# A change to a kernel

A Trainium2 kernel in raw Bass for eight cores. Each change is traced through the code before it is run; then its result is given, and at the end why.

## The inputs

From the reference program:

~~~python
kernel_name = 'mk_dlrm_tower_d1_rec_r8_9814b5'
~~~

The reference program's inputs, by name, type and shape, before any split over the cores:

~~~text
dense_ctx: float32 [2048, 16]
ids: int32 [2048, 40]
tbl_0: float32 [12500, 32]
tbl_1: float32 [1250, 32]
tbl_2: float32 [1000, 32]
tbl_3: float32 [12500, 32]
tbl_4: float32 [125000, 32]
tbl_5: float32 [125000, 32]
tbl_6: float32 [1000, 32]
tbl_7: float32 [125000, 32]
tbl_8: float32 [1250, 32]
tbl_9: float32 [1000, 32]
tbl_10: float32 [12500, 32]
tbl_11: float32 [1250, 32]
tbl_12: float32 [125000, 32]
tbl_13: float32 [12500, 32]
tbl_14: float32 [1250, 32]
tbl_15: float32 [1000, 32]
tbl_16: float32 [12500, 32]
tbl_17: float32 [12500, 32]
tbl_18: float32 [125000, 32]
tbl_19: float32 [12500, 32]
tbl_20: float32 [125000, 32]
tbl_21: float32 [1000, 32]
tbl_22: float32 [1000, 32]
tbl_23: float32 [1000, 32]
tbl_24: float32 [12500, 32]
tbl_25: float32 [12500, 32]
tbl_26: float32 [12500, 32]
tbl_27: float32 [1250, 32]
tbl_28: float32 [1000, 32]
tbl_29: float32 [1000, 32]
tbl_30: float32 [1000, 32]
tbl_31: float32 [12500, 32]
tbl_32: float32 [1000, 32]
tbl_33: float32 [1250, 32]
tbl_34: float32 [12500, 32]
tbl_35: float32 [1000, 32]
tbl_36: float32 [1000, 32]
tbl_37: float32 [1250, 32]
tbl_38: float32 [1000, 32]
tbl_39: float32 [12500, 32]
W_top1: float32 [796, 512]
b_top1: float32 [512]
W_top2: float32 [512, 256]
b_top2: float32 [256]
W_top3: float32 [256, 1]
L0_rec_W: float32 [780, 32, 32]
~~~

## The kernel

This version passes the check below. Lines that stand in the diff are not repeated here, as marked.

~~~python
# ... lines 1 to 3 stand in the diff
from concourse import mybir
from concourse.alu_op_type import AluOpType as ALU
F32 = mybir.dt.float32
I32 = mybir.dt.int32
ACT = mybir.ActivationFunctionType
CORES = 8
P = 128
FIELDS = 40
DIM = 32
PER = P // DIM
GROUPS = FIELDS // PER
BATCH = 2048
ROWS = BATCH // CORES
BT = ROWS // P
DENSE = 16
H1, H2 = 512, 256
M1, M2 = H1 // P, H2 // P
KIND = "HHGHGHGGGG"
HOT_AT = [n for n in range(GROUPS) if KIND[n] == "H"]
COLD_AT = [n for n in range(GROUPS) if KIND[n] == "G"]
HOT_GROUPS = len(HOT_AT)
SMALL = (2, 6, 9, 15, 21, 22, 23, 28, 29, 30, 32, 35, 36, 38, 1, 8, 11, 14, 27, 33)[:PER * HOT_GROUPS]
SMALL_ROWS = (1000,) * 14 + (1250,) * 6
HOT = len(SMALL)
GROUP_ROWS = [max(SMALL_ROWS[PER * g:PER * (g + 1)]) for g in range(HOT_GROUPS)]
LOW_BITS = [3 if rows <= 8 * P else 4 for rows in GROUP_ROWS]
LOW = [1 << bits for bits in LOW_BITS]
HIGH = [-(-rows // low) for rows, low in zip(GROUP_ROWS, LOW)]
PARTS = [low * DIM // P for low in LOW]
TABLE_COLS = [PER * low * DIM for low in LOW]
TABLE_AT = [sum(TABLE_COLS[:g]) for g in range(HOT_GROUPS + 1)]
COLD = tuple(f for f in range(FIELDS) if f not in SMALL)
ORDER = [0] * FIELDS
for _i, _n in enumerate(HOT_AT):
# ... lines 38 to 58 stand in the diff
UNITS = len(UNIT_LIST)
TWO_BLOCKS = 2 * P // (TILES * PER)
LAST = UNITS // TWO_BLOCKS * TWO_BLOCKS
ZBLOCKS = 2 * (UNITS // TWO_BLOCKS) + 1
SELS = P // (4 * PER)
assert UNITS - LAST == 2
def z_place(u, j):
    if u >= LAST:
        return ZBLOCKS - 1, DIM * j + PER * (u - LAST)
    r = u % TWO_BLOCKS
    return 2 * (u // TWO_BLOCKS) + j % 2, DIM * (2 * (r % 2) + j // 2) + PER * (r // 2)
FIRST_COL = []
_cols = 0
for _u in UNIT_LIST:
    if _u[0] == "quad":
        FIRST_COL.append(_cols if _u[2] == 0 else FIRST_COL[-1])
        _cols += 2 * P if _u[2] == 1 else 0
    else:
        FIRST_COL.append(_cols)
        _cols += TILES * P
W_COLS = _cols
PIECES = 3
def end_col(u):
    return FIRST_COL[u] + (2 if UNIT_LIST[u][0] == "quad" else TILES) * P
def tile_pairs(u):
    unit, out = UNIT_LIST[u], []
    for j in range(TILES):
        i, k = divmod(j, 2)
        if unit[0] == "quad":
            n, h = unit[1][k]
            q = 2 * unit[2] + i
            out.append((FIRST_COL[u] + P * k, [(q, PER * n + q, h, range(PER))]))
        elif unit[0] == "half":
# ... lines 92 to 99 stand in the diff
    if unit[0] == "quad":
        return max(n for n, _ in unit[1])
    return unit[1][0] if unit[0] == "half" else unit[1] + 1
PIECE_ENDS = []
for _p in range(PIECES):
    _want = W_COLS * (_p + 1) // PIECES
    PIECE_ENDS.append(min((end_col(u) for u in range(UNITS) if end_col(u) >= _want), default=W_COLS))
PIECE_ENDS[-1] = W_COLS
PIECE_OF = [min(p for p in range(PIECES) if PIECE_ENDS[p] >= end_col(u)) for u in range(UNITS)]
T_RING = 3
# ... lines 110 to 188 stand in the diff
DRAINS = [x for x in ORDERED if x[0] in ("drain_hot", "drain_units")]
DRAIN_OF = {}
for _i, _x in enumerate(DRAINS):
    if _x[0] == "drain_hot":
        DRAIN_OF[PRODUCT_OF["hot", _x[2], _x[3]]] = _i
    else:
        DRAIN_OF[PRODUCT_OF["unit", _x[1]]] = DRAIN_OF[PRODUCT_OF["unit", _x[1] + 1]] = _i
DRAIN_OF_UNITS = {x[1]: i for i, x in enumerate(DRAINS) if x[0] == "drain_units"}
DRAIN_NUMBER = {x[1:]: i for i, x in enumerate(DRAINS)}
ZOUTS = [x[1] for x in ORDERED if x[0] == "zout"]
# ... lines 199 to 204 stand in the diff
        def sb(name, shape, dt=F32):
            return ctx.enter_context(nc.sbuf_tensor(name, shape, dt))
        def ps(name, shape):
            return ctx.enter_context(nc.psum_tensor(name, shape, F32))
        def sem(name):
            return ctx.enter_context(nc.semaphore(name))
        idx = sb("idx", [P, BT, FIELDS], I32)
        low = sb("low", [P, HOT_GROUPS, PER * ROWS], I32)
        high = sb("high", [P, PER * ROWS], I32)
        one_hots = sb("one_hots", [P, 2, PER, ROWS])
        consts_sb = sb("consts_sb", [P, CONSTS])
        table = sb("table", [P, TABLE_AT[-1]])
        gathered = sb("gathered", [P, len(COLD_AT), BT, P])
        emb = sb("emb", [P, GROUPS, ROWS])
        w_sb = sb("w_sb", [P, W_COLS])
        prod = sb("prod", [P, PROD_RING, TILES, ROWS])
        z = sb("z", [P, ZBLOCKS, ROWS])
        dense_sb = sb("dense_sb", [DENSE, ROWS + H1])
        dense, w1_dense = dense_sb[:, 0:ROWS], dense_sb[:, ROWS:]
        middle_sb = sb("middle_sb", [P, len(LATE), ROWS])
        w1_sb = sb("w1_sb", [P, ZBLOCKS, H1])
        w2_sb = sb("w2_sb", [P, M1, H2])
        h1 = sb("h1", [P, M1, ROWS])
        h2 = sb("h2", [P, M2, ROWS])
        y = sb("y_sb", [1, ROWS])
        blank = sb("blank", [P, ROWS])
        blank2 = sb("blank2", [P, 1])
        pause = sb("pause", [P, PAUSE])
        ident = consts_sb[:, IDENT:IDENT + P]
        sel = consts_sb[:, SEL:SEL + SELS * DIM].rearrange("p (r m) -> p r m", r=SELS)
        fold = consts_sb[:, FOLD:FOLD + DIM]
        row_number = consts_sb[:, ROW:ROW + 1]
        low_number = consts_sb[:, LOWS:LOWS + max(PARTS)]
        b1_sb = consts_sb[:, B1:B1 + M1]
        b2_sb = consts_sb[:, B2:B2 + M2]
        w3_sb = consts_sb[:, W3:W3 + M2]
        t_ps = ps("t_ps", [P, T_RING, TILES, ROWS])
        h1_ps = ps("h1_ps", [P, M1 - len(LATE), ROWS])
        z_ps = ps("z_ps", [P, 2, ROWS])
        idx_loaded = sem("idx_loaded")
        hot_loaded = [sem(f"hot_loaded{g}") for g in range(HOT_GROUPS)]
        consts_loaded = sem("consts_loaded")
        table_loaded = [sem(f"table_loaded{g}") for g in range(HOT_GROUPS)]
        dense_loaded = sem("dense_loaded")
        w_loaded = [sem(f"w_loaded{p}") for p in range(PIECES)]
        w1_loaded = sem("w1_loaded")
        w2_loaded = sem("w2_loaded")
        gather_done = [sem(f"gather_done{i}") for i in range(len(COLD_AT))]
        paused = sem("paused")
        blank_ready = sem("blank_ready")
        low_ready = sem("low_ready")
        high_ready = sem("high_ready")
        hot_ready = sem("hot_ready")
        t_ready = sem("t_ready")
        p_ready = sem("p_ready")
        drained = sem("drained")
        turned = sem("turned")
        emb_ready = sem("emb_ready")
        z_out = sem("z_out")
        middle_ready = sem("middle_ready")
        middle_out = sem("middle_out")
        h1_ready = sem("h1_ready")
        late_ready = sem("late_ready")
        b1_ready = sem("b1_ready")
        a1_ready = sem("a1_ready")
        h2_ready = sem("h2_ready")
        a2_ready = sem("a2_ready")
        y_ready = sem("y_ready")
        y_copied = sem("y_copied")
        y_stored = sem("y_stored")
        block = ctx.enter_context(nc.Block())
        @block.sync
        def _(sp):
            def load_hot(g):
                own = slice(TABLE_AT[g], TABLE_AT[g + 1])
                sp.dma_start(low[:, g, :], hot_ids[g:g + 1, :].broadcast_to([P, PER * ROWS])).then_inc(hot_loaded[g], 16)
                if g == 0:
                    sp.dma_start(consts_sb[:, :], consts).then_inc(consts_loaded, 16)
                sp.dma_start(table[0:HIGH[g], own], hot_tables[0:HIGH[g], own]).then_inc(table_loaded[g], 16)
            def load_weights(p):
                first = PIECE_ENDS[p - 1] if p else 0
                sp.dma_start(w_sb[:, first:PIECE_ENDS[p]], weights[:, first:PIECE_ENDS[p]]).then_inc(w_loaded[p], 16)
            sp.dma_start(idx[:, :, :], ids).then_inc(idx_loaded, 16)
            load_hot(0)
            load_hot(1)
            load_weights(0)
            for g in range(2, HOT_GROUPS):
                load_hot(g)
            load_weights(1)
            sp.dma_start(dense_sb[:, :], dense_w).then_inc(dense_loaded, 16)
            sp.dma_start(w1_sb[:, :, :], w1).then_inc(w1_loaded, 16)
            load_weights(2)
            sp.dma_start(w2_sb[:, :, :], w2).then_inc(w2_loaded, 16)
        @block.gpsimd
        def _(pool):
            pool.wait_ge(idx_loaded, 16)
            for i, n in enumerate(COLD_AT):
                for q in range(PER):
                    k = PER * n + q
                    for t in range(BT):
                        nc.gpsimd.indirect_dma_start(
                            gathered[:, i, t, DIM * q:DIM * (q + 1)], None, tables[ORDER[k]],
                            bass.IndirectOffsetOnAxis(ap=idx[:, t, k:k + 1], axis=0),
                        ).then_inc(gather_done[i], 16)
                        before = BT * (PER * i + q) + t
                        if before:
                            pool.wait_ge(paused, before)
                        nc.gpsimd.memset(pause[:, :], 0.0).then_inc(paused, 1)
        @block.tensor
        def _(pe):
            def warm():
                pe.wait_ge(blank_ready, 1)
                for _ in range(WARM):
                    nc.tensor.matmul(z_ps[:, 0, :], blank[:, 0:P], blank[:, :], start=True, stop=True)
            def slot_free(s):
                if s < T_RING:
                    return
                what = SLOTS[s - T_RING]
                if what[0] == "turn":
                    pe.wait_ge(emb_ready, what[1] + 1)
                elif what[0] == "middle":
                    pe.wait_ge(middle_out, 1)
                else:
                    pe.wait_ge(p_ready, PRODUCT_OF[what] + 1)
            def fill_hot(s):
                _, g, part = SLOTS[s]
                slot_free(s)
                if part == 0:
                    pe.wait_ge(table_loaded[g], 16)
                    pe.wait_ge(hot_ready, g + 1)
                for q in range(PER):
                    col = TABLE_AT[g] + LOW[g] * DIM * q + P * part
                    last = nc.tensor.matmul(t_ps[:, s % T_RING, q, :], table[0:HIGH[g], col:col + P],
                                            one_hots[0:HIGH[g], g % 2, q, :], start=True, stop=True)
                last.then_inc(t_ready, 1)
            def drain_hot(s, g, part):
                i = PRODUCT_OF["hot", g, part]
                if part == 0:
                    slot_free(s)
                if (g, part) == (0, 0):
                    pe.wait_ge(consts_loaded, 16)
                pe.wait_ge(p_ready, i + 1)
                for q in range(PER):
                    last = nc.tensor.matmul(t_ps[DIM * q:DIM * (q + 1), s % T_RING, 0, :], fold,
                                            prod[:, i % PROD_RING, q, :], start=(part == 0), stop=(part == PARTS[g] - 1))
                last.then_inc(drained, 1)
            def turn(s, n):
                i = COLD_AT.index(n)
                slot_free(s)
                pe.wait_ge(gather_done[i], 16 * PER * BT)
                for t in range(BT):
                    last = nc.tensor.transpose(t_ps[:, s % T_RING, 0, P * t:P * (t + 1)], gathered[:, i, t, :], ident)
                last.then_inc(turned, 1)
# ... lines 358 to 391 stand in the diff
                    pe.wait_ge(z_out, u // TWO_BLOCKS)
                pe.wait_ge(p_ready, i[1] + 1)
                if u < LAST:
                    r = u % TWO_BLOCKS // 2
                    for c in range(4):
                        last = nc.tensor.matmul(z_ps[DIM * c:DIM * (c + 1), :, :], sel[:, r, :],
                                                prod[:, i[c // 2] % PROD_RING, 2 * (c % 2):2 * (c % 2) + 2, :],
                                                start=(r == 0), stop=(r == SELS - 1))
                else:
                    for r in range(2):
                        for j in range(TILES):
# ... lines 403 to 455 stand in the diff
                    last = nc.tensor.matmul(t_ps[0:1, s3 % T_RING, 0, :], w3_sb[:, k:k + 1], h2[:, k, :],
                                            start=(k == 0), stop=(k == M2 - 1))
                last.then_inc(y_ready, 1)
            for step, *a in ORDERED:
                if step == "warm":
                    warm()
                elif step == "fill_hot":
                    fill_hot(*a)
                elif step == "drain_hot":
# ... lines 465 to 482 stand in the diff
        def _(act):
            def emb_out(s, n):
                done = nc.scalar.copy(emb[:, n, :], t_ps[:, s % T_RING, 0, :])
                if KIND[n] == "H":
                    done._wait_ge(drained, DRAIN_NUMBER[s, HOT_AT.index(n), PARTS[HOT_AT.index(n)] - 1] + 1)
                else:
                    done._wait_ge(turned, COLD_AT.index(n) + 1)
                done.then_inc(emb_ready, 1)
            def zout(blocks):
                u = TWO_BLOCKS * (blocks[0] // 2 + 1) - 2 if len(blocks) == 2 else LAST
                n = len(blocks)
# ... lines 494 to 505 stand in the diff
                for m in range(M2):
                    done = nc.scalar.activation(h2[:, m, :], t_ps[:, s2 % T_RING, 2 * m, :], ACT.Relu,
                                                bias=b2_sb[:, m:m + 1])
                    done._wait_ge(h2_ready, m + 1)
                    done.then_inc(a2_ready, 1)
                done = nc.scalar.copy(y[0:1, :], t_ps[0:1, s3 % T_RING, 0, :])
                done._wait_ge(y_ready, 1)
                done.then_inc(y_copied, 1)
                act.wait_ge(y_copied, 1)
                act.dma_start(out, y[0:1, :]).then_inc(y_stored, 16)
            act.wait_ge(blank_ready, 1)
            nc.scalar.activation(blank2[:, :], blank[:, 0:1], ACT.Relu)
            act.wait_ge(consts_loaded, 16)
            for step, *a in ORDERED:
                if step == "out":
# ... lines 521 to 528 stand in the diff
        @block.vector
        def _(dve):
            def one_hot(g):
                if g >= 1:
                    dve.wait_ge(hot_ready, g)
                dve.wait_ge(hot_loaded[g], 16)
                nc.vector.tensor_scalar(high[:, :], low[:, g, :], LOW_BITS[g], None,
                                        ALU.logical_shift_right).then_inc(high_ready, 1)
                dve.wait_ge(high_ready, g + 1)
                nc.vector.tensor_scalar(low[:, g, :], low[:, g, :], LOW[g] - 1, None,
                                        ALU.bitwise_and).then_inc(low_ready, 1)
                if g == 0:
                    dve.wait_ge(consts_loaded, 16)
                if g >= 2:
                    dve.wait_ge(t_ready, PRODUCT_OF["hot", g - 2, PARTS[g - 2] - 1] + 1)
                nc.vector.tensor_scalar(one_hots[0:HIGH[g], g % 2, :, :].rearrange("p q b -> p (q b)"),
                                        high[0:HIGH[g], :], row_number[0:HIGH[g]], None, ALU.is_equal).then_inc(hot_ready, 1)
            def product(i):
                what, s = PRODUCTS[i], PRODUCT_SLOT[i]
                if what[0] == "hot":
                    done = product_hot(i, s, *what[1:])
                else:
                    done = product_unit(i, s, what[1])
                done._wait_ge(t_ready, i + 1)
                done.then_inc(p_ready, 1)
            def product_hot(i, s, g, part):
                if part == 0:
                    dve.wait_ge(low_ready, g + 1)
                return nc.vector.scalar_tensor_tensor(prod[:, i % PROD_RING, :, :].rearrange("p q b -> p (q b)"), low[:, g, :],
                                                      low_number[:, part:part + 1],
                                                      t_ps[:, s % T_RING, :, :].rearrange("p q b -> p (q b)"),
                                                      ALU.is_equal, ALU.mult)
            def product_unit(i, s, u):
                unit = UNIT_LIST[u]
                result, first = (x.rearrange("p (i k) b -> p i k b", i=2) for x in
                                 (prod[:, i % PROD_RING, :, :], t_ps[:, s % T_RING, :, :]))
                if unit[0] == "quad":
                    h, g = (x[1] for x in unit[1])
                    second = emb[:, h:g + 1:max(g - h, 1), :].unsqueeze(1)
# ... lines 568 to 574 stand in the diff
                    done = nc.vector.tensor_scalar(h1[:, m, :], t_ps[:, s % T_RING, i, :], b1_sb[:, m:m + 1], 0.0,
                                                   ALU.add, ALU.max)
                    done._wait_ge(late_ready, 1)
                    done.then_inc(b1_ready, 1)
            nc.vector.memset(blank[:, :], 0.0).then_inc(blank_ready, 1)
            for step, *a in ORDERED:
                if step == "one_hot":
# ... lines 582 to 594 stand in the diff
ROW = FOLD + DIM
LOWS = ROW + 1
B1 = LOWS + max(PARTS)
B2 = B1 + M1
W3 = B2 + M2
CONSTS = W3 + M2 + 3
def pair_number(i, j):
    return i * FIELDS - i * (i + 1) // 2 + (j - i - 1)
def pair_of(first, second):
    return pair_number(min(first, second), max(first, second)), first > second
def build(shapes):
    nc = bass.Bass("TRN2", target_bir_lowering=False)
    aps = {k: nc.dram_tensor(k, shape, mybir.dt.from_np(dtype), kind="ExternalInput").ap()
           for k, (shape, dtype) in shapes.items()}
    out = nc.dram_tensor("y", (1, ROWS), F32, kind="ExternalOutput").ap()
    tower(nc, aps["ids"], aps["hot_ids"], aps["consts"], aps["hot_tables"], aps["dense_w"],
          {f: aps[f"tbl_{f}"] for f in COLD}, aps["weights"], aps["w1"], aps["w2"], out)
    return nc
def kernel(**inputs):
    from concourse.bass_utils import run_bass_kernel_spmd
    a = {k: np.asarray(v) for k, v in inputs.items()}
    pairs = a["L0_rec_W"]
    turned = pairs.transpose(0, 2, 1)
    weights = np.zeros((PER, DIM, W_COLS // DIM, DIM), np.float32)
    w1 = np.zeros((P, ZBLOCKS, H1), np.float32)
    for u in range(UNITS):
        for j, (col, fields) in enumerate(tile_pairs(u)):
            block, row = z_place(u, j)
            for q, field, h, places in fields:
                for p in places:
                    k, is_turned = pair_of(ORDER[field], ORDER[PER * h + p])
                    weights[q, :, col // DIM + p, :] = turned[k] if is_turned else pairs[k]
                    w1[row + p, block] = a["W_top1"][k]
    consts = np.zeros((P, CONSTS), np.float32)
    consts[np.arange(P), IDENT + np.arange(P)] = 1.0
    for r in range(SELS):
        for p in range(PER):
            consts[DIM * p:DIM * (p + 1), SEL + DIM * r + PER * r + p] = 1.0
    consts[np.arange(P), FOLD + np.arange(P) % DIM] = 1.0
    consts[:, ROW] = np.arange(P)
    for part in range(max(PARTS)):
        consts[:, LOWS + part] = P // DIM * part + np.arange(P) // DIM
    consts[:, B1:B1 + M1] = a["b_top1"].reshape(M1, P).T
    consts[:, B2:B2 + M2] = a["b_top2"].reshape(M2, P).T
    consts[:, W3:W3 + M2] = a["W_top3"].reshape(M2, P).T
    hot_tables = np.zeros((P, TABLE_AT[-1]), np.float32)
    for i, f in enumerate(SMALL):
        g, q = divmod(i, PER)
        rows = np.zeros((HIGH[g] * LOW[g], DIM), np.float32)
        rows[:SMALL_ROWS[i]] = a[f"tbl_{f}"]
        col = TABLE_AT[g] + LOW[g] * DIM * q
        hot_tables[:HIGH[g], col:col + LOW[g] * DIM] = rows.reshape(HIGH[g], LOW[g] * DIM)
    shared = {
        "weights": weights.reshape(P, W_COLS),
        "w1": w1,
        "consts": consts,
        "hot_tables": hot_tables,
        "w2": np.ascontiguousarray(a["W_top2"].reshape(M1, P, H2).transpose(1, 0, 2)),
    }
    for f in COLD:
        shared[f"tbl_{f}"] = np.ascontiguousarray(a[f"tbl_{f}"])
    ids = a["ids"][:, list(ORDER)].reshape(CORES, BT, P, FIELDS).transpose(0, 2, 1, 3)
    hot_ids = a["ids"][:, list(SMALL)].reshape(CORES, ROWS, HOT_GROUPS, PER).transpose(0, 2, 3, 1)
    hot_ids = hot_ids.reshape(CORES, HOT_GROUPS, PER * ROWS)
    dense_t = a["dense_ctx"].reshape(CORES, ROWS, DENSE).transpose(0, 2, 1)
    dense_w = [np.concatenate([dense_t[c], a["W_top1"][-DENSE:]], axis=1) for c in range(CORES)]
    maps = [{**shared, "ids": np.ascontiguousarray(ids[c]), "hot_ids": np.ascontiguousarray(hot_ids[c]),
             "dense_w": np.ascontiguousarray(dense_w[c])}
            for c in range(CORES)]
    nc = build({k: (v.shape, v.dtype) for k, v in maps[0].items()})
    r = run_bass_kernel_spmd(nc, maps, core_ids=list(range(CORES)))
    return np.concatenate([r.results[c]["y"].reshape(ROWS, 1) for c in range(CORES)])
~~~

## The check

Each version is built for the chip and then run in the instruction-level simulator with its race detector on. The run must end, and the outputs must be finite and agree with the reference within bounds. A version can fail by a data race, a semaphore race, a deadlock, NaN or inf, wrong values, a read of memory that it has not written, or a refusal by the build. The simulator fills memory that was never written with NaN and refuses most reads of bytes that still belong to an earlier tile.

## Change 1, to the kernel above

~~~diff
--- before.py
+++ after.py
@@ -1,3 +1,4 @@
+import math
 from contextlib import ExitStack
 import numpy as np
 import concourse.bass as bass
@@ -38,21 +39,23 @@
     ORDER[PER * _n:PER * (_n + 1)] = SMALL[PER * _i:PER * (_i + 1)]
 for _i, _n in enumerate(COLD_AT):
     ORDER[PER * _n:PER * (_n + 1)] = COLD[PER * _i:PER * (_i + 1)]
-DIAGONAL = (((0, (1, 2)), (2, (3,)), (3, (0,))), ((1, (2, 3)),))
+DIAGONAL = (((0, (1, 2)), (1, (3,))), ((2, (1, 3)), (3, (0,))))
 TILES = 4
 def all_units():
     halves = [(n, h) for n in range(GROUPS) for h in range(n)]
     at = [[] for _ in range(GROUPS)]
-    waiting = []
+    waiting, diagonals = [], []
     for n in range(GROUPS):
         waiting += [(m, h) for m, h in halves if m == n]
         while len(waiting) > 1:
             two = sorted((waiting.pop(0), waiting.pop(0)), key=lambda x: x[1])
             at[n] += [("quad", two, 0), ("quad", two, 1)]
         if n % 2:
-            at[n].append(("diagonal", n - 1))
-    for half in waiting:
-        at[GROUPS - 1].append(("half", half))
+            diagonals.append(("diagonal", n - 1))
+        if len(diagonals) == 2:
+            at[n] += diagonals
+            diagonals = []
+    at[GROUPS - 1] += diagonals + [("half", half) for half in waiting]
     return at
 UNITS_AT = all_units()
 UNIT_LIST = [u for us in UNITS_AT for u in us]
@@ -92,8 +95,8 @@
             n, h = unit[1]
             out.append((FIRST_COL[u] + P * j, [(j, PER * n + j, h, range(PER))]))
         else:
-            n = unit[1] + i
-            out.append((FIRST_COL[u] + P * j, [(q, PER * n + q, n, places) for q, places in DIAGONAL[k]]))
+            n = unit[1] + k
+            out.append((FIRST_COL[u] + P * j, [(q, PER * n + q, n, places) for q, places in DIAGONAL[i]]))
     return out
 def last_group(u):
     unit = UNIT_LIST[u]
@@ -110,79 +113,164 @@
 PROD_RING = 8
 WARM = 8
 PAUSE = 240
-LATE = (2, 3)
+EARLY, LATE = (0, 1), (2, 3)
 MIDDLE = 4
-LAYER2_ORDER = (0, 2, 1, 3)
+HOT_IDS_AT = (15, 38, 64, 77)
+TABLES_AT = (34, 42, 67, 93)
+WEIGHTS_AT = (77, 105, 128)
+LAYER1_AT = 130
+GATHER_AT, GATHER_STEP = 17, 27
+START = 17
+MATMUL_TO_OTHER, TO_MATMUL = 0.6, 0.45
+ONE_HOT, PRODUCT, COPY, COPY2 = 5.1, 2.7, 1.2, 1.6
+class Plan:
+    def __init__(self):
+        self.order = [("warm",)]
+        self.slots = []
+        self.free = [0.0] * T_RING
+        self.pe, self.dve, self.act = START, 0.0, 0.0
+        self.emb = []
+        self.one_hot = []
+        self.filled = [0] * HOT_GROUPS
+        self.folded = [0] * HOT_GROUPS
+        self.hot_product = {}
+        self.fold_slot = {}
+        self.unit = 0
+        self.undrained = []
+        self.z_at = {}
+        self.z_free = 0.0
+        self.middle_out = None
+        layer1 = [("middle", k, m) for k in ("dense", *range(MIDDLE)) for m in LATE]
+        layer1 += [("early", k, m) for k in ("dense", *range(ZBLOCKS - 1)) for m in EARLY]
+        layer1 += [("late", k, m) for k in ("middle", *range(MIDDLE, ZBLOCKS - 1)) for m in LATE]
+        layer1 += [(kind, ZBLOCKS - 1, m) for kind, ms in (("early", EARLY), ("late", LATE)) for m in ms]
+        self.layer1 = layer1
+    def slot(self, *what):
+        self.slots.append(what)
+        return len(self.slots) - 1
+    def slot_at(self, ahead=0):
+        return max(self.free[(len(self.slots) + i) % T_RING] for i in range(ahead + 1))
+    def one_hots_before(self, time):
+        while len(self.one_hot) < HOT_GROUPS:
+            g = len(self.one_hot)
+            if g >= 2 and self.filled[g - 2] < PARTS[g - 2]:
+                return
+            start = max(self.dve, HOT_IDS_AT[g])
+            if start + ONE_HOT > time:
+                return
+            self.dve = start + ONE_HOT
+            self.one_hot.append(self.dve)
+            self.order.append(("one_hot", g))
+    def product(self, s):
+        self.dve = max(self.dve, self.pe + MATMUL_TO_OTHER) + PRODUCT
+        self.free[s % T_RING] = self.dve
+        return self.dve
+    def copied(self, length):
+        self.act = max(self.act, self.pe + MATMUL_TO_OTHER) + length
+        return self.act
+    def could_start(self):
+        out = []
+        hot = next((g for g in range(HOT_GROUPS) if self.folded[g] < PARTS[g]), None)
+        n = len(self.emb)
+        if hot is not None and HOT_AT[hot] == n:
+            filled, folded = self.filled[hot], self.folded[hot]
+            if filled < PARTS[hot] and filled - folded < 2:
+                self.one_hots_before(math.inf)
+                out.append((max(self.slot_at(), TABLES_AT[hot], self.one_hot[hot]), 1, ("fill_hot", hot, filled)))
+            if filled > folded and (folded or filled > 1):
+                ready = self.hot_product[hot, folded]
+                out.append((ready if folded else max(ready, self.slot_at()), 1, ("drain_hot", hot, folded)))
+        elif n < GROUPS:
+            i = COLD_AT.index(n)
+            out.append((max(self.slot_at(), GATHER_AT + GATHER_STEP * (i + 1)), 1, ("turn", n)))
+        u = self.unit
+        if u < UNITS and max(last_group(u), last_group(u + 1)) < n and len(self.undrained) < 2:
+            out.append((max(self.slot_at(1), self.emb[last_group(u)], self.emb[last_group(u + 1)],
+                            WEIGHTS_AT[PIECE_OF[u + 1]]), 0, ("fill_two", u)))
+        if self.undrained:
+            u, ready = self.undrained[0]
+            out.append((ready if u % TWO_BLOCKS else max(ready, self.z_free), 2, ("drain_units", u)))
+        if self.layer1:
+            kind, k, m = self.layer1[0]
+            ready = LAYER1_AT if k == "dense" else self.slot_at() if k == "middle" else self.z_at.get(k)
+            if kind == "early" and k == "dense":
+                ready = max(ready, self.middle_out)
+            if ready is not None and (k != "middle" or u == UNITS):
+                out.append((max(ready, LAYER1_AT), 3, ("layer1", kind, k, m)))
+        return [(max(self.pe, ready + TO_MATMUL), rank, step) for ready, rank, step in out if ready < math.inf]
+    def choose(self):
+        steps = self.could_start()
+        if not steps:
+            return None
+        first = min(steps, key=lambda x: (round(2 * x[0]), x[1]))
+        others = [x for x in steps if x[1] < 3]
+        if first[1] == 3 and others and first[0] + 1 > min(x[0] for x in others) + 0.7:
+            first = min(others, key=lambda x: (round(2 * x[0]), x[1]))
+        return first
+    def take(self, start, step):
+        kind, *a = step
+        if kind == "fill_hot":
+            g, part = a
+            self.one_hots_before(start + 4)
+            s = self.slot("hot", g, part)
+            self.pe = start + 4
+            self.order.append(("fill_hot", s))
+            self.hot_product[g, part] = self.product(s)
+            self.filled[g] += 1
+        elif kind == "drain_hot":
+            g, part = a
+            if part == 0:
+                self.fold_slot[g] = self.slot("turn", HOT_AT[g])
+                self.free[self.fold_slot[g] % T_RING] = math.inf
+            s = self.fold_slot[g]
+            self.pe = start + 1
+            self.order.append(("drain_hot", s, g, part))
+            self.folded[g] += 1
+            if self.folded[g] == PARTS[g]:
+                self.free[s % T_RING] = self.copied(COPY)
+                self.emb.append(self.act)
+                self.order.append(("out", s, HOT_AT[g]))
+        elif kind == "turn":
+            s = self.slot("turn", a[0])
+            self.pe = start + 1.4
+            self.free[s % T_RING] = self.copied(COPY)
+            self.emb.append(self.act)
+            self.order += [("turn", s, a[0]), ("out", s, a[0])]
+        elif kind == "fill_two":
+            u = a[0]
+            length = 2 if UNIT_LIST[u][0] == "quad" else 4
+            self.one_hots_before(start + length)
+            self.pe = start + length
+            s = [self.slot("unit", u), self.slot("unit", u + 1)]
+            self.order.append(("fill_two", s, u))
+            self.product(s[0])
+            self.undrained.append((u, self.product(s[1])))
+            self.unit += 2
+        elif kind == "drain_units":
+            u = self.undrained.pop(0)[0]
+            self.pe = start + 2
+            self.order.append(("drain_units", u))
+            if (u + 2) % TWO_BLOCKS == 0 or u + 2 == UNITS:
+                blocks = sorted({z_place(u, j)[0] for j in range(TILES)})
+                self.order.append(("zout", blocks))
+                self.z_free = self.copied(COPY2)
+                self.z_at.update({k: self.z_free for k in blocks})
+        else:
+            self.layer1.pop(0)
+            self.pe = start + 1
+            if a[1:] == ["middle", LATE[0]]:
+                self.slot("late")
+            self.order.append(step)
+            if a == ["middle", MIDDLE - 1, LATE[-1]]:
+                self.order.append(("middle_out",))
+                self.middle_out = self.copied(COPY2)
 def steps():
-    order = [("warm",), ("one_hot", 0), ("one_hot", 1)]
-    slots = []
-    products = []
-    waiting = []
-    layer1 = []
-    def slot(*what):
-        slots.append(what)
-        if what[0] in ("hot", "unit"):
-            products.append(what)
-        return len(slots) - 1
-    def drain_two():
-        u = waiting.pop(0)
-        waiting.pop(0)
-        order.append(("drain_units", u))
-        if (u + 2) % TWO_BLOCKS == 0 or u + 2 == UNITS:
-            blocks = sorted({z_place(u, j)[0] for j in range(TILES)})
-            order.append(("zout", blocks))
-            layer1.extend([("rest",)] + [("layer1", k, m) for k in blocks for m in range(M1) if m not in LATE])
-    def piece_of_layer1():
-        if layer1:
-            order.append(layer1.pop(0))
-    unit = 0
-    for n in range(GROUPS):
-        if KIND[n] == "H":
-            g = HOT_AT.index(n)
-            while len(waiting) > 1:
-                drain_two()
-            order += [("fill_hot", slot("hot", g, 0)), ("fill_hot", slot("hot", g, 1))]
-            s = slot("turn", n)
-            for part in range(PARTS[g]):
-                order.append(("drain_hot", s, g, part))
-                if part + 2 < PARTS[g]:
-                    order.append(("fill_hot", slot("hot", g, part + 2)))
-            order.append(("out", s, n))
-            if g + 2 < HOT_GROUPS:
-                order.append(("one_hot", g + 2))
-        else:
-            if n == GROUPS - 1:
-                order.append(("middle", slot("middle")))
-            s = slot("turn", n)
-            order += [("turn", s, n), ("out", s, n)]
-        if n + 1 < GROUPS and KIND[n + 1] == "H" and n < 1:
-            continue
-        ready = [u for m in range(n + 1) for u in range(UNITS) if u >= unit and UNIT_LIST[u] in UNITS_AT[m]]
-        while ready:
-            if UNIT_LIST[ready[0]][0] == "quad":
-                two = [ready.pop(0), ready.pop(0)]
-                order.append(("fill_two", [slot("unit", u) for u in two], two))
-            else:
-                two = [ready.pop(0)]
-                order.append(("fill_one", slot("unit", two[0]), two[0]))
-            unit += len(two)
-            while len(waiting) > 1:
-                drain_two()
-            piece_of_layer1()
-            piece_of_layer1()
-            waiting.extend(two)
-    while len(waiting) > 1:
-        drain_two()
-    last_ones = [x for x in layer1 if x != ("rest",)]
-    early = [x for x in last_ones if x[1] < ZBLOCKS - 1]
-    order[-2:-2] = early
-    order += last_ones[len(early):]
-    late = slot("late")
-    before_last = next(i for i, x in enumerate(order) if x == ("zout", [ZBLOCKS - 1])) - 1
-    order[before_last:before_last] = [("late_layer1", late, k, m) for k in range(MIDDLE, ZBLOCKS - 1) for m in LATE]
-    order += [("late_layer1", late, ZBLOCKS - 1, m) for m in LATE]
-    order.append(("layers23", slot("layer2"), slot("layer3")))
-    return order, slots, products
+    plan = Plan()
+    while (step := plan.choose()) is not None:
+        plan.take(step[0], step[2])
+    assert plan.unit == UNITS and not plan.undrained and not plan.layer1
+    plan.order.append(("layers23", plan.slot("layer2"), plan.slot("layer3")))
+    return plan.order, plan.slots, [what for what in plan.slots if what[0] in ("hot", "unit")]
 ORDERED, SLOTS, PRODUCTS = steps()
 PRODUCT_OF = {what: i for i, what in enumerate(PRODUCTS)}
 PRODUCT_SLOT = [SLOTS.index(what) for what in PRODUCTS]
@@ -199,6 +287,9 @@
 ZOUT_OF = {k: i for i, ks in enumerate(ZOUTS) for k in ks}
 assert [x[2] for x in ORDERED if x[0] == "out"] == list(range(GROUPS))
 FIRST_OF_GROUP = [u for u in range(UNITS) if last_group(u) > max([last_group(v) for v in range(u)], default=-1)]
+LATE_SLOT = SLOTS.index(("late",))
+_layer1 = [x[1:] for x in ORDERED if x[0] == "layer1" and x[2] not in ("dense", "middle")]
+FIRST_OF_Z = [x for i, x in enumerate(_layer1) if ZOUT_OF[x[1]] not in [ZOUT_OF[y[1]] for y in _layer1[:i]]]
 FIRST_OF_PIECE = [u for u in range(UNITS) if PIECE_OF[u] not in [PIECE_OF[v] for v in range(u)]]
 def tower(nc, ids, hot_ids, consts, hot_tables, dense_w, tables, weights, w1, w2, out):
     with ExitStack() as ctx:
@@ -358,34 +449,37 @@
             def tile(s, u, j):
                 col, fields = tile_pairs(u)[j]
                 q, f = fields[0][:2]
-                rows = slice(DIM * q, DIM * (q + 1)) if UNIT_LIST[u][0] == "quad" else slice(0, P)
-                return nc.tensor.matmul(t_ps[:, s % T_RING, j, :], w_sb[rows, col:col + P],
-                                        emb[rows, f // PER, :], start=True, stop=True)
+                rows = slice(DIM * q, DIM * (q + 1))
+                if UNIT_LIST[u][0] != "quad":
+                    rows = slice(P // 2 * (q // 2), P // 2 * (q // 2 + 1))
+                return nc.tensor.matmul(t_ps[:, s % T_RING, j, :], w_sb[rows, col:col + P], emb[rows, f // PER, :],
+                                        start=True, stop=True)
             def unit_ready(u):
                 if u in FIRST_OF_PIECE:
                     pe.wait_ge(w_loaded[PIECE_OF[u]], 16)
                 if u in FIRST_OF_GROUP:
                     pe.wait_ge(emb_ready, last_group(u) + 1)
-            def fill_one(s, u):
+            def fill_two(s, u):
                 unit_ready(u)
-                slot_free(s)
-                for j in range(TILES):
-                    last = tile(s, u, j)
-                last.then_inc(t_ready, 1)
-            def fill_two(s, u):
-                unit_ready(u[0])
-                unit_ready(u[1])
-                if s[0] >= T_RING and not SLOTS[s[0] - T_RING][0] == SLOTS[s[1] - T_RING][0] == "unit":
+                unit_ready(u + 1)
+                if s[0] >= T_RING and not {SLOTS[i - T_RING][0] for i in s} <= {"unit", "hot"}:
                     slot_free(s[0])
                 slot_free(s[1])
-                tile(s[0], u[0], 0)
-                tile(s[0], u[0], 2)
-                tile(s[1], u[1], 0)
-                tile(s[1], u[1], 2)
-                tile(s[0], u[0], 1)
-                tile(s[0], u[0], 3).then_inc(t_ready, 1)
-                tile(s[1], u[1], 1)
-                tile(s[1], u[1], 3).then_inc(t_ready, 1)
+                if UNIT_LIST[u][0] == "quad":
+                    tile(s[0], u, 0)
+                    tile(s[0], u, 2)
+                    tile(s[1], u + 1, 0)
+                    tile(s[1], u + 1, 2)
+                    tile(s[0], u, 1)
+                    tile(s[0], u, 3).then_inc(t_ready, 1)
+                    tile(s[1], u + 1, 1)
+                    tile(s[1], u + 1, 3).then_inc(t_ready, 1)
+                else:
+                    for i in range(2):
+                        tile(s[i], u + i, 0)
+                        tile(s[i], u + i, 2)
+                        tile(s[i], u + i, 1)
+                        tile(s[i], u + i, 3).then_inc(t_ready, 1)
             def drain_units(u):
                 i = PRODUCT_OF["unit", u], PRODUCT_OF["unit", u + 1]
                 if u % TWO_BLOCKS == 0 and u:
@@ -403,53 +497,45 @@
                             last = nc.tensor.matmul(z_ps[DIM * j:DIM * (j + 1), 0, :], sel[:, r, :],
                                                     prod[:, i[r] % PROD_RING, j, :], start=(r == 0), stop=(r == 1))
                 last.then_inc(drained, 1)
-            def layer1(k, m):
-                if m == 0:
-                    pe.wait_ge(z_out, ZOUT_OF[k] + 1)
-                if (k, m) == (0, 0):
+            def layer1(kind, k, m):
+                i = m % len(LATE)
+                into = t_ps[:, LATE_SLOT % T_RING, i, :] if kind == "late" else h1_ps[:, i, :]
+                if (kind, k, i) == ("middle", "dense", 0):
                     pe.wait_ge(w1_loaded, 16)
                     pe.wait_ge(dense_loaded, 16)
-                    for i in range(M1 - len(LATE)):
-                        nc.tensor.matmul(h1_ps[:, i, :], w1_dense[:, P * i:P * (i + 1)], dense,
-                                         start=(i == 0), stop=False, skip_group_check=True)
-                last = nc.tensor.matmul(h1_ps[:, m, :], w1_sb[:, k, P * m:P * (m + 1)], z[:, k, :],
-                                        start=False, stop=(k == ZBLOCKS - 1), skip_group_check=True)
-                if k == ZBLOCKS - 1 and m == M1 - len(LATE) - 1:
-                    last.then_inc(h1_ready, 1)
-            def middle(s):
-                slot_free(s)
-                for i, m in enumerate(LATE):
-                    nc.tensor.matmul(t_ps[:, s % T_RING, i, :], w1_dense[:, P * m:P * (m + 1)], dense,
-                                     start=(i == 0), stop=False, skip_group_check=True)
-                for k in range(MIDDLE):
-                    for i, m in enumerate(LATE):
-                        last = nc.tensor.matmul(t_ps[:, s % T_RING, i, :], w1_sb[:, k, P * m:P * (m + 1)], z[:, k, :],
-                                                start=False, stop=(k == MIDDLE - 1), skip_group_check=True)
-                last.then_inc(middle_ready, 1)
-            def late_layer1(s, k, m):
-                i = LATE.index(m)
-                if (k, i) == (MIDDLE, 0):
-                    slot_free(s)
-                    for j in range(len(LATE)):
-                        nc.tensor.matmul(t_ps[:, s % T_RING, j, :], ident, middle_sb[:, j, :],
-                                         start=(j == 0), stop=False, skip_group_check=True)
-                last = nc.tensor.matmul(t_ps[:, s % T_RING, i, :], w1_sb[:, k, P * m:P * (m + 1)], z[:, k, :],
-                                        start=False, stop=(k == ZBLOCKS - 1), skip_group_check=True)
-                if (k, m) == (ZBLOCKS - 1, LATE[-1]):
-                    last.then_inc(late_ready, 1)
+                if (kind, k, i) == ("early", "dense", 0):
+                    pe.wait_ge(middle_out, 1)
+                if (k, i) == ("middle", 0):
+                    slot_free(LATE_SLOT)
+                if k == "dense":
+                    pair = w1_dense[:, P * m:P * (m + 1)], dense
+                elif k == "middle":
+                    pair = ident, middle_sb[:, i, :]
+                else:
+                    pair = w1_sb[:, k, P * m:P * (m + 1)], z[:, k, :]
+                    if (kind, k, m) in FIRST_OF_Z:
+                        pe.wait_ge(z_out, ZOUT_OF[k] + 1)
+                done = nc.tensor.matmul(into, *pair, start=(k in ("dense", "middle") and i == 0),
+                                        stop=(k == (MIDDLE if kind == "middle" else ZBLOCKS) - 1), skip_group_check=True)
+                if (kind, k, m) == ("middle", MIDDLE - 1, LATE[-1]):
+                    done.then_inc(middle_ready, 1)
+                elif (kind, k, m) == ("early", ZBLOCKS - 1, EARLY[-1]):
+                    done.then_inc(h1_ready, 1)
+                elif (kind, k, m) == ("late", ZBLOCKS - 1, LATE[-1]):
+                    done.then_inc(late_ready, 1)
             def layers23(s2, s3):
                 pe.wait_ge(w2_loaded, 16)
                 slot_free(s2)
                 slot_free(s3)
-                for k in LAYER2_ORDER:
+                for k in range(M1):
                     if k in LATE:
                         pe.wait_ge(b1_ready, LATE.index(k) + 1)
                     else:
                         pe.wait_ge(a1_ready, k + 1)
                     for m in range(M2):
                         last = nc.tensor.matmul(t_ps[:, s2 % T_RING, 2 * m, :], w2_sb[:, k, P * m:P * (m + 1)], h1[:, k, :],
-                                                start=(k == LAYER2_ORDER[0]), stop=(k == LAYER2_ORDER[-1]))
-                        if k == LAYER2_ORDER[-1]:
+                                                start=(k == 0), stop=(k == M1 - 1))
+                        if k == M1 - 1:
                             last.then_inc(h2_ready, 1)
                 for k in range(M2):
                     pe.wait_ge(a2_ready, k + 1)
@@ -465,18 +551,12 @@
                     drain_hot(*a)
                 elif step == "turn":
                     turn(*a)
-                elif step == "fill_one":
-                    fill_one(*a)
                 elif step == "fill_two":
                     fill_two(*a)
                 elif step == "drain_units":
                     drain_units(*a)
                 elif step == "layer1":
                     layer1(*a)
-                elif step == "middle":
-                    middle(*a)
-                elif step == "late_layer1":
-                    late_layer1(*a)
                 elif step == "layers23":
                     layers23(*a)
         @block.scalar
@@ -494,12 +574,12 @@
                 done = nc.scalar.copy(z[:, blocks[0]:blocks[0] + n, :], z_ps[:, 0:n, :])
                 done._wait_ge(drained, DRAIN_OF_UNITS[u] + 1)
                 done.then_inc(z_out, 1)
-            def middle(s):
-                done = nc.scalar.copy(middle_sb[:, :, :], t_ps[:, s % T_RING, 0:len(LATE), :])
+            def middle():
+                done = nc.scalar.copy(middle_sb[:, :, :], h1_ps[:, :, :])
                 done._wait_ge(middle_ready, 1)
                 done.then_inc(middle_out, 1)
             def layers123(s2, s3):
-                for m in range(M1 - len(LATE)):
+                for m in EARLY:
                     done = nc.scalar.activation(h1[:, m, :], h1_ps[:, m, :], ACT.Relu, bias=b1_sb[:, m:m + 1])
                     done._wait_ge(h1_ready, 1)
                     done.then_inc(a1_ready, 1)
@@ -521,8 +601,8 @@
                     emb_out(*a)
                 elif step == "zout":
                     zout(*a)
-                elif step == "middle":
-                    middle(*a)
+                elif step == "middle_out":
+                    middle()
                 elif step == "layers23":
                     layers123(*a)
             act.wait_ge(y_stored, 16)
@@ -568,7 +648,7 @@
                 elif unit[0] == "half":
                     second = emb[:, unit[1][1]:unit[1][1] + 1, :].unsqueeze(1)
                 else:
-                    second = emb[:, unit[1]:unit[1] + 2, :].unsqueeze(2)
+                    second = emb[:, unit[1]:unit[1] + 2, :].unsqueeze(1)
                 return nc.vector.tensor_tensor(result, first, second.broadcast_to([P, 2, 2, ROWS]), ALU.mult)
             def layer1_out(s):
                 for i, m in enumerate(LATE):
@@ -582,13 +662,11 @@
                     one_hot(*a)
                 elif step == "fill_hot":
                     product(PRODUCT_OF[SLOTS[a[0]]])
-                elif step == "fill_one":
-                    product(PRODUCT_OF[SLOTS[a[0]]])
                 elif step == "fill_two":
                     for s in a[0]:
                         product(PRODUCT_OF[SLOTS[s]])
                 elif step == "layers23":
-                    layer1_out(SLOTS.index(("late",)))
+                    layer1_out(LATE_SLOT)
 IDENT = 0
 SEL = IDENT + P
 FOLD = SEL + SELS * DIM
~~~

### Trace

1. Hunks in order.
 - `import math`.
 - `DIAGONAL` is regrouped, and diagonals are emitted in pairs.
 - `tile_pairs` swaps the roles of `i` and `k` for diagonals.
 - `steps()` becomes the timing-driven `Plan`: slot order, one_hot order, drain order and layer1 order.
 - `LATE_SLOT` and `FIRST_OF_Z` are new.
 - `tile` uses 64-row halves for non-quads. `fill_one` goes, and `fill_two` gets a second form and a changed slot wait.
 - `layer1(kind, k, m)` replaces `middle` and `late_layer1`; the middle sum moves to `h1_ps`.
 - Layer 2 order is 0 to 3. ACT's `middle()` reads `h1_ps`. The DVE diagonal uses `unsqueeze(1)`.

2. Unit pairing. `fill_two` takes u and u+1. By group: n=2 gives 2 units, n=3 gives 4+2 diagonals, n=4 gives 4, n=5 gives 4, n=6 gives 6, n=7 gives 8+2, n=8 gives 8, n=9 gives 8 plus a diagonal and a half. The sum is 50, with every pair aligned. LAST = 48, so `UNITS - LAST == 2` holds, and ZBLOCKS = 7.

3. Diagonal values. i=0 carries (0,1),(0,2),(1,3); i=1 carries (2,1),(2,3),(3,0). These are all six pairs, once each. The group is `unit[1] + k`. `second = emb[:, unit[1]:unit[1] + 2, :].unsqueeze(1)` broadcasts over i and indexes the group by k, which matches. `tile` uses rows 0:64 for q=0 and 64:128 for q=2, and both fields of a tile lie in that half. For the half unit, q=j and only its 32 rows hold nonzero weights in those columns, so rows `64*(q//2)` suffice. Unused outputs are zero.

4. Do two row tiles share a PSUM bank? A slot has four 1 KiB tiles: 0 and 1 in one bank, 2 and 3 in the next. Diagonal tiles 0,1 use rows 0:64 and tiles 2,3 use rows 64:128. The half unit splits the same way. The Trainium skill's PSUM page names different row tiles in one bank as a collision; here each bank has one row tile. Slots 3*8 KiB/2... stated in banks: t_ps 6, h1_ps 1, z_ps 1, total 8.

5. Correction of the size wording in step 4: a slot is 4*256*4 = 4096 bytes, two banks, so three slots take six. The conclusion is unchanged.

6. Does the planner get stuck? Hot groups have PARTS 2, 2, 2, 4. After a fold slot is taken, its `free` is infinite and only two later slots exist. Hot 3 needs slots for parts 2 and 3; a `fill_two` taking both would strand it. `one_hots_before(math.inf)` also pulls one_hot 2 before fill(1,0) and one_hot 3 before fill(2,0), giving DVE times 69.1 and 82.1. Running on:
 - fill(1,0) uses slot 3, fill(1,1) slot 4, fold 5, turn of n=2 slot 6 with emb at 79.15.
 - fill(2,0) slot 7, units 0,1 slots 8,9, fill(2,1) slot 10, fold 11, turn of n=4 slot 12.
 - fill(3,0) starts 95.75 in slot 13; units 2,3 take 14,15 at 99.75; fill(3,1) takes 16 at 103.5; the fold takes 17 at 107.5.
 - Then fill(3,2) is possible at 108.9 and `fill_two` only at 111.6, so part 2 gets slot 18. Slots 19,20 now include the fold position, so `fill_two` is infinite; drain(3,1), then fill(3,3) in slot 19.
 The plan completes hot 3. Later phases have turns, units and layer 1, whose slots have finite times.

7. Early one_hot safety. one_hot 2 overwrites `one_hots[.., 0]` after waiting `t_ready` for hot 0's last part; one_hot 3 does so for hot 1. `filled[g - 2] < PARTS[g - 2]` places it after those fills in ORDERED. `high` is reused only after `hot_ready >= g`. `low` has its own row per g. The waits all point backward in ORDERED, so no cycle forms.

8. Slot wait in `fill_two`. If both slots three back are unit or hot, only `slot_free(s[1])` runs. Products are numbered in slot order and DVE finishes in order, so its `p_ready` value covers s[0]. For units 0,1 in slots 8,9, the predecessors are 5 (turn) and 6 (turn), so both waits run. For slots 14,15, 11 and 12 are turns: both waits run.

9. Is `prod` overwritten before its drain? `product` waits only `t_ready >= i + 1`, so the drain of product i-8 must precede fill i on TensorE. The skill's TensorE page says MATMULs complete in program order. `len(self.undrained) < 2` limits units to two pairs. The worst printed stretch is u2,u3,h31,h32,h33 before drain_units(2), five products; hot product h30 waits across u2,u3,h31, four. Below eight. In the unit-only phase at most four are pending.

10. `layer1`. Middle runs dense,0..3 for m=2,3 in `h1_ps`, start on i=0 only: the bank's bits clear, and i=1 overwrites its disjoint columns, as the skill's PSUM page allows. `middle_ready` increments at k=3, m=3. Early dense waits `middle_out >= 1` before its start matmul, closing ACT's read of the same bank. `self.middle_out` is set before early heads the list. z waits: middle k=0 waits 1, k=2 waits 2, early k=4 waits 3, early k=6 waits 4. Late accesses follow on the same queue. z_ps reuse keeps `pe.wait_ge(z_out, u // TWO_BLOCKS)`.

11. Late slot. It is taken only when `u == UNITS`, so late, layer2 and layer3 are consecutive slots. `slot_free` never meets ("late",), which would have no product. late_ready, h1_ready and the DVE reads use separate slots or banks. Layer 2 waits a1_ready 1,2 then b1_ready 1,2; m=0 and m=1 are in different banks, so ACT may read one while the other is written.

12. `w_loaded` waits: piece 0 ends at column 3072, the first quad pair of n=6; `unit_ready` is called for both u and u+1. `emb` reads by DVE follow `t_ready`, whose matmuls waited on `emb_ready`. Removed `fill_one` and `rest` steps have no remaining dispatch or use.

13. The riskiest new access is the reuse of `h1_ps` for the early sums after the middle sum; `pe.wait_ge(middle_out, 1)` closes it. The `prod` ring rests on the planned order and the count in step 9. No fault was found; the forecast is a pass.

Verdict before the run: it passes the check (chance of passing: 88 in 100).

### Result

The version passed the check. It also gave the right result on a Trainium2 chip.

## Why change 1 passed

A near version failed with a data race:

~~~text
PsumBankConflict: PSUM bank conflict (core 0): Activation READ(h1_ps) and the earlier PE WRITE(h1_ps) both use PSUM bank 6, partitions 0-31, and nothing orders them: the earlier instruction is PE instruction #436 and engine Activation is only synchronized with PE instructions through #435.
Prior Instruction I-815 :  PE Matmult out=[dt.float32@h1_ps_set+256:[[512, 128], [1, 256]]] in=[dt.float32@z_set+1536:[[1792, 128], [1, 256]], dt.float32@w1_sb_set+3200:[[3584, 128], [1, 128]]] start_tensor_calc=False stop_tensor_calc=True tile_size=(128, 128) tile_position=(0, 0)  update:S[h1_ready]++1
[cut]
~~~

From that version to this one:

~~~diff
--- before.py
+++ after.py
@@ -520,7 +520,7 @@
                 if (kind, k, m) == ("middle", MIDDLE - 1, LATE[-1]):
                     done.then_inc(middle_ready, 1)
-                elif (kind, k) == ("early", ZBLOCKS - 1):
+                elif (kind, k, m) == ("early", ZBLOCKS - 1, EARLY[-1]):
                     done.then_inc(h1_ready, 1)
-                elif (kind, k) == ("late", ZBLOCKS - 1):
+                elif (kind, k, m) == ("late", ZBLOCKS - 1, LATE[-1]):
                     done.then_inc(late_ready, 1)
             def layers23(s2, s3):
@@ -582,5 +582,5 @@
                 for m in EARLY:
                     done = nc.scalar.activation(h1[:, m, :], h1_ps[:, m, :], ACT.Relu, bias=b1_sb[:, m:m + 1])
-                    done._wait_ge(h1_ready, m + 1)
+                    done._wait_ge(h1_ready, 1)
                     done.then_inc(a1_ready, 1)
                 for m in range(M2):
@@ -655,5 +655,5 @@
                     done = nc.vector.tensor_scalar(h1[:, m, :], t_ps[:, s % T_RING, i, :], b1_sb[:, m:m + 1], 0.0,
                                                    ALU.add, ALU.max)
-                    done._wait_ge(late_ready, i + 1)
+                    done._wait_ge(late_ready, 1)
                     done.then_inc(b1_ready, 1)
             nc.vector.memset(blank[:, :], 0.0).then_inc(blank_ready, 1)
~~~

The tight spot is the end of layer 1. `h1_ps` is `[P, M1 - len(LATE), ROWS]` in float32: 2 × 256 × 4 = 2048 bytes, one whole bank, so m=0 and m=1 share it. The Trainium skill's PSUM page says that two engines must be kept apart by bank and quadrant, whatever the addresses.

The last writes are k=6, m=0 and then m=1. `elif (kind, k, m) == ("early", ZBLOCKS - 1, EARLY[-1]):` signals once, after m=1. MATMULs complete in program order, so `done._wait_ge(h1_ready, 1)` holds ACT until both are done.

The near version matched `(kind, k)` and waited for `m + 1`. ACT's read of m=0 could then start after the first increment, while I-815 wrote `h1_ps_set+256`, the m=1 half. The message says this: PE is #436, ACT is synchronized only through #435, and both use bank 6. The bank and the missing order come from the message; the shape comes from the code.

The late pair has the same form: tiles 0 and 1 of one slot share a bank, read by DVE. Its early signal would likely have raced too (not run). The reuse of `h1_ps` after the middle sum is closed by `pe.wait_ge(middle_out, 1)`.

The trace in hindsight. The forecast was right, but the line that mattered most was not tested. Step 10 closed the first reuse of `h1_ps`. Step 11 says that "late_ready, h1_ready and the DVE reads use separate slots or banks", yet never draws on steps 4 and 10, by which m=0 and m=1 of `h1_ps` share one bank, to test ACT's wait at the end of layer 1, nor quotes the single increment on `EARLY[-1]`.

Step 9 is false in "`product` waits only `t_ready >= i + 1`": for part 0, `product_hot` also waits `low_ready` for g + 1. The ring count is unaffected.

Recounted and right: 50 units, 7 z blocks, piece 0 ending at column 3072, planner times 69.1, 82.1, 95.75, 103.5, 108.9 and 111.6. The pass settles the doubts over the planner, the ring and `fill_two` for this kernel.

To carry over. When a change moves the matmuls that signal another engine, compute whether the outputs share a 2 KiB PSUM bank and quadrant; if they do, check that the reader's wait can be met only after the last write there that does not itself wait for the reader, not after the write of its own columns.
